# A change to a kernel

A Trainium2 kernel in raw Bass. Each change is traced through the code before it is run; then its result is given, and at the end why.

## The inputs

From the reference program:

~~~python
kernel_name = 'mk_conv_preact_d4_conv_nchw256_3a5a90'
~~~

The reference program's inputs, by name, type and shape:

~~~text
x: float32 [2, 256, 56, 56]
L0_conv_qkv_w: float32 [768, 256]
L0_conv_qkv_b: float32 [768]
L0_conv_proj_w: float32 [256, 256]
L0_conv_proj_b: float32 [256]
L0_conv_relative_bias: float32 [169, 8]
L1_conv_kernel: float32 [4, 4]
L2_conv_cfc: float32 [256, 2]
L2_conv_theta_w: float32 [128, 256]
L2_conv_theta_b: float32 [128]
L2_conv_phi_w: float32 [128, 256]
L2_conv_phi_b: float32 [128]
L2_conv_g_w: float32 [128, 256]
L2_conv_g_b: float32 [128]
L2_conv_out_w: float32 [256, 128]
L2_conv_out_b: float32 [256]
L3_conv_Wq: float32 [128, 256]
L3_conv_Wk: float32 [128, 256]
L3_conv_Wv: float32 [128, 256]
L3_conv_Wo: float32 [256, 128]
L3_conv_base_w: float32 [1, 1]
L3_conv_spline_w: float32 [1, 1, 8]
L3_conv_spline_scaler: float32 [1, 1]
~~~

## The kernel

This version passes the check below. Parts that the changes do not touch are left out, as marked.

~~~python
from contextlib import ExitStack, contextmanager
import numpy as np
import concourse.bass as bass
from concourse import mybir
F32 = mybir.dt.float32
ALU = mybir.AluOpType
ACT = mybir.ActivationFunctionType
AX = mybir.AxisListType
P = 128
B = 2
HALVES = 2
UNITS = B * HALVES
IMG = 56
L = IMG * IMG
CHUNK = 8 * IMG
CHUNKS = L // CHUNK
GN_EPS = 1e-5
WS = 7
GRID = IMG - WS + 1
KEYS = WS * WS
HEADS0 = 8
HD0 = 32
TILE = 2 * IMG
TILES = L // TILE
DY_STEP = 356
DX_STEP = 51
WIN = 4
COLS = (WS + 1) * WS * WIN
# ... lines 29 to 33 left out
PAIR_W = 104
ONEHOT_OFF = 147
BIAS_ROWS = GRID + IMG + 2 * (TILES - 1)
ONEHOT_W = ONEHOT_OFF + BIAS_ROWS + 36
BIAS_ROW = (WS * WIN + 6 * WIN) * HEADS0
# ... lines 39 to 44 left out
SUB = HALF // 4
KNOT_H = 2.4
KNOT_IN, KNOT_OUT = 1.2, 3.6
W_QKV, W_PROJ, W_THETA, W_PHI, W_G, W_OUT, W_Q3, W_K3, W_V3, W_O3, W_BLOCKS = \
# ... lines 49 to 67 left out
def window_mask():
# ... lines 69 to 71 left out
    for t in range(TILES):
        row = 2 * t + p // IMG
        for w in range(WIN):
            place = 2 * t + 50 * (p // IMG) + col - KEYS * w
# ... lines 76 to 95 left out
            def _(sp):
                for s in made:
                    sp.sem_clear(s)
class OnChip:
    pass
def conv_preact_kernel(nc, x, qkv_w, qkv_b, proj_w, proj_b, rel_bias, fir, cfc, theta_w, theta_b,
                       phi_w, phi_b, g_w, g_b, out_w, out_b, wq3, wk3, wv3, wo3, base_w, spline_w,
                       spline_scaler, mask_dram, spline_m, out):
    with ExitStack() as ctx:
        def sb(name, shape):
            return ctx.enter_context(nc.sbuf_tensor(name, shape, F32))
        m = OnChip()
        m.X = sb("X", [P, UNITS, L])
        m.WT = sb("WT", [P, W_BLOCKS, P])
# ... lines 110 to 114 left out
        m.qkvb = sb("qkvb", [P, 6])
        m.pbias = sb("pbias", [P, HALVES])
        m.vbias = sb("vbias", [P, HALVES * P])
# ... lines 118 to 127 left out
        bias_dram = nc.dram_tensor("bias_rows_dram", (BIAS_ROWS, BIAS_ROW), F32, kind="Internal").ap()
# ... lines 129 to 137 left out
def opening(nc, m, a, bias_dram):
    with ExitStack() as st:
        sem = st.enter_context(signals(nc, "load"))
        wnat = st.enter_context(nc.sbuf_tensor("wnat", [P, W_BLOCKS, P], F32))
        turned = [st.enter_context(nc.psum_tensor(f"turned{i}", [P, 4, P], F32)) for i in range(2)]
        sb = lambda name, shape: st.enter_context(nc.sbuf_tensor(name, shape, F32))
# ... lines 144 to 148 left out
        rows = [sb(f"bias_rows{k}", [P, BIAS_ROW]) for k in range(2)]
# ... lines 150 to 158 left out
        with nc.Block() as block:
            @block.sync
            def _(sp):
                sp.dma_start(wnat[:, W_QKV:W_QKV + 12, :].rearrange("p (o i) c -> p o (i c)", o=6),
                             a["qkv_w"].rearrange("(o p) c -> p o c", p=P)).then_inc(qkv_loaded, 16)
                for u in range(UNITS):
                    sp.dma_start(m.X[:, u, :], a["x"][u // 2, (u % 2) * P:(u % 2 + 1) * P].rearrange("c h w -> c (h w)")).then_inc(x_loaded[u], 16)
# ... lines 166 to 170 left out
                for w, at in ((a["out_w"], W_OUT), (a["wo3"], W_O3)):
                    sp.dma_start(wnat[:, at:at + 2, :], w.rearrange("(o p) c -> p o c", p=P)).then_inc(w_loaded, 16)
                for k, (u0, nu) in enumerate(blocks0):
                    sp.wait_ge(copied, k + 1)
                    sp.dma_start(bias_dram[u0:u0 + nu, :], rows[k][0:nu, :]).then_inc(stored, 16)
                sp.wait_ge(stored, 32)
# ... lines 177 to 222 left out
            def _(pe):
                def turn(n):
# ... lines 225 to 235 left out
                for k, (u0, nu) in enumerate(blocks0):
                    def place(s):
                        return m.onehot[:, ONEHOT_OFF + u0 + s:ONEHOT_OFF + u0 + s + nu]
                    for dy in range(WS):
                        for w in range(WIN):
                            at = (dy * WIN + w) * HEADS0
                            pe.matmul(rp[k][0:nu, at:at + HEADS0], place(6 * dy - KEYS * w), m.rb[:, 3, 3, :], start=True, stop=True)
                    for w in range(WIN):
                        for side in range(2):
                            at = (WS * WIN + w * 6 + 3 * side) * HEADS0
# ... lines 246 to 254 left out
            def _(dve):
# ... lines 256 to 259 left out
                def keep(n):
                    dve.wait_ge(w_turned, n + 1)
                    dve.tensor_copy(m.WT[:, 4 * n:4 * n + 4, :], turned[n % 2][:, :, :]).then_inc(w_copied, 1)
# ... lines 263 to 276 left out
                for k, (u0, nu) in enumerate(blocks0):
                    dve.wait_ge(laid_out, k + 1)
                    dve.tensor_copy(rows[k][0:nu, :], rp[k][0:nu, 0:BIAS_ROW]).then_inc(copied, 1)
# ... lines 280 to 295 left out
def group_norm_stats(nc, m, tag):
    with ExitStack() as st:
        sem = st.enter_context(signals(nc, tag))
        sb = lambda name, shape: st.enter_context(nc.sbuf_tensor(name + tag, shape, F32))
# ... lines 300 to 308 left out
        chain, moments, grouped, var_ready, std_ready = (sem(n) for n in ("gn_chain", "gn_moments", "gn_grouped", "gn_var", "gn_std"))
# ... lines 310 to 341 left out
            def _(pe):
                pe.wait_ge(moments, 2)
                pe.matmul(gp[:, :], m.group[:, :], e2[:, :, :].rearrange("p u s -> p (u s)"), start=True, stop=True).then_inc(grouped, 1)
            @block.scalar
            def _(act):
                act.wait_ge(var_ready, 1)
                act.activation(gstd[:, :], geps[:, :], ACT.Sqrt).then_inc(std_ready, 1)
                act.wait_ge(std_ready, 1)
def attention0(nc, m, b, mask_dram, bias_dram):
    scale = float(HD0) ** -0.5
    with ExitStack() as outer:
        keep = lambda name, shape: outer.enter_context(nc.sbuf_tensor(f"{name}_{b}", shape, F32))
        xn = keep("xn0", [P, HALVES, L])
# ... lines 355 to 363 stand in the diff
        sem = st.enter_context(signals(nc, f"p0_{b}"))
        qp = [st.enter_context(nc.psum_tensor(f"qp{i}_{b}", [P, 8, IMG], F32)) for i in range(4)]
        normed, cleared, q_made, q_placed, qb_ready = (sem(n) for n in ("xn_ready", "cleared", "q_made", "q_placed", "qb_ready"))
        with nc.Block() as block:
            @block.vector
            def _(dve):
                u = HALVES * b
                dve.tensor_scalar(xn[:, 0, :], m.X[:, u, :], m.rstd[:, u:u + 1], m.nbias[:, u:u + 1], ALU.mult, ALU.add).then_inc(normed, 1)
                dve.tensor_scalar(qb[:, :], m.qkvb[:, 0:2], scale, None, ALU.mult).then_inc(qb_ready, 1)
                dve.wait_ge(qb_ready, 1)
            @block.gpsimd
            def _(pool):
                pool.memset(Q[:, :, GRID * GRID:PAIR0 + 6], 0.0).then_inc(cleared, 1)
                pool.memset(Q[:, :, CORNER0 - 6:CORNER0], 0.0).then_inc(cleared, 1)
                pool.memset(O[:, :, :], 0.0).then_inc(cleared, 1)
                pool.wait_ge(cleared, 3)
            @block.tensor
            def _(pe):
                pe.wait_ge(normed, HALVES)
                for n in range(HALVES * CHUNKS):
                    k, o = n // HALVES, n % HALVES
                    if n >= 4:
                        pe.wait_ge(q_placed, n - 3)
                    for i in range(HALVES):
                        mm = pe.matmul(qp[n % 4][:, :, :].rearrange("p r c -> p (r c)"), m.WT[:, W_QKV + 2 * o + i, :],
                                       xn[:, i, CHUNK * k:CHUNK * (k + 1)], start=(i == 0), stop=(i == HALVES - 1))
                    mm.then_inc(q_made, 1)
            @block.scalar
            def _(act):
                u = HALVES * b + 1
                act.activation(xn[:, 1, :], m.X[:, u, :], ACT.Identity, bias=m.nbias[:, u:u + 1], scale=m.rstd[:, u:u + 1]).then_inc(normed, 1)
                act.wait_ge(qb_ready, 1)
                act.wait_ge(cleared, 2)
                for n in range(HALVES * CHUNKS):
# ... lines 398 to 400 left out
                    def place(dst, rows, cols):
                        src = qp[n % 4][:, rows[0] - 8 * k:rows[1] - 8 * k, cols[0]:cols[1]]
                        placed[0] = act.activation(dst, src, ACT.Identity, bias=qb[:, o:o + 1], scale=scale)
                    def span(at, rows, row_step, cols):
                        return Q[:, o, at:at + rows * row_step].rearrange("p (r c) -> p r c", c=row_step)[:, :, 0:cols]
                    r0, r1 = max(3, 8 * k), min(53, 8 * k + 8)
                    place(span((r0 - 3) * GRID, r1 - r0, GRID, GRID), (r0, r1), (3, 53))
                    place(span(PAIR0 + 6 * (r0 - 3) + 3, r1 - r0, 6, 3), (r0, r1), (0, 3))
                    place(span(PAIR0 + 6 * (r0 - 2), r1 - r0, 6, 3), (r0, r1), (53, 56))
                    if k == 0:
                        place(span(EXTRA + DX_STEP, 3, DX_STEP, GRID), (0, 3), (3, 53))
                        place(span(CORNER0, 4, 3, 3), (0, 4), (0, 3))
                        place(span(CORNER0 + 12, 4, 3, 3), (0, 4), (53, 56))
                    if k == CHUNKS - 1:
                        place(span(EXTRA + 4 * DX_STEP + BOTTOM_SHIFT, 3, DX_STEP, GRID), (53, 56), (3, 53))
                        place(span(CORNER0 + 24, 4, 3, 3), (52, 56), (0, 3))
# ... lines 417 to 423 stand in the diff
        ps = lambda name, shape: st.enter_context(nc.psum_tensor(f"{name}_{b}", shape, F32))
        xt = [sb(f"xt{r}", [P, HALVES, TILE]) for r in range(2)]
        qt = [sb(f"qt{r}", [P, HALVES, COLS]) for r in range(2)]
        kt = [sb(f"kt{r}", [P, HALVES, TILE]) for r in range(2)]
        vt = [sb(f"vt{r}", [TILE, HALVES * P]) for r in range(2)]
        rows = [sb(f"rows{r}", [TILE, BIAS_ROW]) for r in range(2)]
        mask = [sb(f"mask{r}", [TILE, COLS]) for r in range(2)]
        bias = [sb(f"bias{r}", [TILE, 4, HALVES, COLS]) for r in range(2)]
        A = [sb(f"A{r}", [TILE, 4, HALVES, COLS]) for r in range(2)]
        kvp = [ps(f"kvp{r}", [P, 512]) for r in range(2)]
        scp = ps("scp", [P, 4, 512])
        op = ps("op", [P, 512])
        xt_ready, qt_ready, kv_ready, bias_ready, scores_made, o_made, o_added, bias_zeroed = (
# ... lines 437 to 443 stand in the diff
                for k in (1, 2):
                    front(eng, 2 * i + k, k % 2, i + k // 2)
                    back(eng, 2 * i + (k - 1), (k - 1) % 2, i)
            front(eng, TILES - 1, 1, TILES // 2 - 1)
            back(eng, TILES - 2, 0, TILES // 2 - 1)
            back(eng, TILES - 1, 1, TILES // 2 - 1)
        def nothing(eng, t, r, turn):
            pass
        def block_cols(view, t):
            return bass.AP(view.tensor, view.offset + 2 * t, [view.ap[0], [DY_STEP, WS + 1], [DX_STEP, WS], [1, WIN]])
        def fixed_cols(view):
            return view.rearrange("p (y x w) -> p y x w", y=WS + 1, x=WS)
        with nc.Block() as block:
            @block.sync
            def _(sp):
                def load(eng, t, r, turn):
                    eng.wait_ge(bias_ready, t + 1)
                    for q in range(2):
# ... lines 462 to 468 stand in the diff
                    eng.wait_ge(kv_made, t + 1)
                    eng.activation(xt[r][:, :, :], xn[:, :, bass.ds(TILE * t, TILE)], ACT.Copy).then_inc(xt_ready, 1)
                    eng.wait_ge(rows_loaded[r], 32 * (turn + 1))
                    eng.wait_ge(scores_added, t + 1)
                    for h in range(4):
                        for f in range(HALVES):
                            dst = bias[r][:, h, f, 0:WS * WS * WIN].rearrange("p (y x w) -> p y x w", y=WS, x=WS)
                            src = rows[r][:, 0:WS * WIN * HEADS0].rearrange("p (y w e) -> p y w e", y=WS, w=WIN)[:, :, :, 4 * f + h]
                            eng.activation(dst, src.unsqueeze(2).to_broadcast([TILE, WS, WS, WIN]), ACT.Copy)
                    for f in range(HALVES):
                        for w in range(WIN):
                            dst = bias[r][:, :, f, WS * WS * WIN:].rearrange("p h (x w) -> p h x w", w=WIN)[:, :, 1:WS, w]
                            at = WS * WIN * HEADS0 + w * 6 * HEADS0
                            src = rows[r][:, at:at + 6 * HEADS0].rearrange("p (s e) -> p e s", e=HEADS0)[:, 4 * f:4 * f + 4, :]
                            last = eng.activation(dst, src, ACT.Copy)
                    last.then_inc(bias_ready, 1)
# ... lines 485 to 487 left out
            def _(pool):
                def stage(eng, t, r, turn):
                    eng.wait_ge(scores_added, t + 1)
                    for f in range(HALVES):
                        eng.tensor_copy(fixed_cols(qt[r][:, f, :]), block_cols(Q[:, f, :], t)).then_inc(qt_ready, 1)
                def apply_mask(eng, t, r, turn):
                    eng.wait_ge(mask_loaded[r], 16 * (turn + 1))
                    eng.wait_ge(scores_added, t + 3)
                    a = A[r][:, :, :, :].rearrange("p h f c -> p (h f) c")
                    eng.tensor_tensor(a, a, mask[r][:, :].unsqueeze(1).to_broadcast([TILE, 8, COLS]), ALU.mult).then_inc(masked, 1)
                pool.sem_inc(masked, 2)
                for r in range(2):
                    pool.memset(bias[r][:, :, :, WS * WS * WIN:].rearrange("p h f c -> p (h f) c"), 0.0).then_inc(bias_zeroed, 1)
                ramp(pool, stage, apply_mask)
            @block.tensor
            def _(pe):
                def front(eng, t, r, turn):
                    eng.wait_ge(xt_ready, t + 1)
                    eng.wait_ge(kv_ready, 3 * (t + 1))
# ... lines 507 to 513 left out
                    mm.then_inc(kv_made, 1)
                    eng.wait_ge(kv_ready, 3 * (t + 3))
                    eng.wait_ge(qt_ready, HALVES * (t + 1))
                    eng.wait_ge(scores_added, t + 2)
                    for f in range(HALVES):
                        for h in range(4):
                            rows = slice(HD0 * h, HD0 * (h + 1))
                            mm = eng.matmul(scp[0:TILE, h, f * COLS:(f + 1) * COLS], kt[r][rows, f, :], qt[r][rows, f, :], start=True, stop=True)
                    mm.then_inc(scores_made, 1)
                def back(eng, t, r, turn):
                    eng.wait_ge(masked, t + 3)
                    eng.wait_ge(o_added, HALVES * (t + 1))
                    for f in range(HALVES):
                        for h in range(4):
                            rows = slice(HD0 * h, HD0 * (h + 1))
                            mm = eng.matmul(op[rows, f * COLS:(f + 1) * COLS], vt[r][:, f * P + HD0 * h:f * P + HD0 * (h + 1)],
                                            A[r][:, h, f, :], start=True, stop=True)
                    mm.then_inc(o_made, 1)
                pe.sem_inc(kv_made, 2)
                ramp(pe, front, back)
            @block.vector
# ... lines 535 to 540 stand in the diff
                    eng.wait_ge(scores_made, t + 1)
                    eng.wait_ge(bias_ready, t + 3)
                    eng.tensor_tensor(A[r][:, :, :, :].rearrange("p h f c -> p h (f c)"), scp[0:TILE, :, 0:HALVES * COLS],
                                      bias[r][:, :, :, :].rearrange("p h f c -> p h (f c)"), ALU.add).then_inc(scores_added, 1)
                def back(eng, t, r, turn):
                    eng.wait_ge(o_made, t + 1)
                    eng.wait_ge(o_added, HALVES * (t + 1))
                    for f in range(HALVES):
                        dst = block_cols(O[:, f, :], t)
                        eng.tensor_tensor(dst, dst, fixed_cols(op[:, f * COLS:(f + 1) * COLS]), ALU.add).then_inc(o_added, 1)
                dve.sem_inc(kv_ready, 6)
                dve.sem_inc(scores_added, 2)
                dve.sem_inc(o_added, HALVES)
# ... lines 554 to 560 stand in the diff
        ps = lambda name, shape: st.enter_context(nc.psum_tensor(f"{name}_{b}", shape, F32))
# ... lines 562 to 580 stand in the diff
        steps += [[0, 1], [2, 3]]
        corner = lambda s: s >= pairs
# ... lines 583 to 598 stand in the diff
                    pool.memset(rows[:, :, :, :, :].rearrange("p f w h q -> p (f w h q)"), 0.0).then_inc(q_zeroed, 1)
                pool.memset(emask[:, :, :].rearrange("p s q -> p (s q)"), 1.0).then_inc(mask_made, 1)
                pool.wait_ge(mask_made, 1)
                pool.affine_select(out=emask[:, 0, :], in_=emask[:, 0, :], compare_op=ALU.is_ge, fill=0.0, base=KEYS - 1, pattern=[[0, 3]],
                                   channel_multiplier=-1).then_inc(mask_made, 1)
                pool.affine_select(out=emask[:, 1, :], in_=emask[:, 1, :], compare_op=ALU.is_ge, fill=0.0, base=-(IMG - 1), pattern=[[0, 3]],
                                   channel_multiplier=1).then_inc(mask_made, 1)
            @block.scalar
            def _(act):
                def spread_queries():
                    for h in range(4):
                        rows = slice(HD0 * h, HD0 * (h + 1))
                        act.activation(qe[rows, :, :, h, :], Q[rows, :, PAIR0 + 6:PAIR0 + 6 + 6 * WINDOWS].rearrange("p f (n q) -> p f n q", q=6),
# ... lines 612 to 625 stand in the diff
                    act.wait_ge(o_made, s + 1)
# ... lines 627 to 637 stand in the diff
                for side in range(2):
                    at = ONEHOT_OFF - (IMG - 1) * side
                    c0 = 4 - 4 * side
                    mm = pe.matmul(sp_[0][0:PAIR_W, 24 * side:24 * side + 24], m.onehot[:, at:at + PAIR_W], m.rb[:, 3, c0:c0 + 3, :], start=True, stop=True)
                for c in range(4):
                    r0, c0 = 3 * (c // 2), 4 * (c % 2)
# ... lines 644 to 695 stand in the diff
            def _(dve):
                dve.wait_ge(eb_made, 1)
                dve.tensor_copy(ebias[:, :, :, :], sp_[0][0:PAIR_W, 0:48].rearrange("p (q f h) -> p f h q", q=6, f=HALVES)).then_inc(eb_ready, 1)
                for c in range(4):
                    src = sp_[1][0:KEYS, 96 * c:96 * c + 96].rearrange("p (q f h) -> p f h q", q=12, f=HALVES)
# ... lines 701 to 734 stand in the diff
        yp = [st.enter_context(nc.psum_tensor(f"yp{i}_{b}", [P, 512], F32)) for i in range(8)]
        y_made, y_added = sem("y_made"), sem("y_added")
        slots = EXTRA + DX_STEP
        spans = [(500 * k, 500) for k in range(5)] + [(slots, 314), (PAIR0 + 6, 294), (CORNER0, 48)]
        with nc.Block() as block:
            @block.tensor
            def _(pe):
                for n in range(2 * len(spans)):
                    f, (at, w) = n % 2, spans[n // 2]
                    if n >= 8:
                        pe.wait_ge(y_added, n - 7)
                    for i in range(HALVES):
                        mm = pe.matmul(yp[n % 8][:, 0:w], m.WT[:, W_PROJ + 2 * f + i, :], O[:, i, at:at + w], start=(i == 0), stop=(i == 1))
                    mm.then_inc(y_made, 1)
            @block.vector
            def _(dve):
                for n in range(2 * len(spans)):
# ... lines 752 to 755 left out
                    last = [None]
# ... lines 757 to 772 left out
                    last[0].then_inc(y_added, 1)
                dve.wait_ge(y_added, 2 * len(spans))
def blur1(nc, m):
# ... lines 776 to 780 left out
    with ExitStack() as st:
        sem = st.enter_context(signals(nc, "blur"))
# ... lines 783 to 785 left out
        cleared, padded, tapped, diag_ready, pe_summed, added = (
            sem(n) for n in ("pad_cleared", "padded", "tapped", "diag_ready", "pe_summed", "unit_added"))
        with nc.Block() as block:
            @block.gpsimd
            def _(pool):
                for r in range(2):
                    pool.memset(pad[r][:, :, :], 0.0).then_inc(cleared, 1)
            @block.scalar
            def _(act):
                for u in range(UNITS):
                    act.wait_ge(cleared, u % 2 + 1)
                    if u >= 2:
                        act.wait_ge(added, CHUNKS * (u - 1))
                    act.activation(pad[u % 2][:, PAD:PAD + IMG, PAD:PAD + IMG], m.X[:, u, :].rearrange("p (r c) -> p r c", c=IMG),
                                   ACT.Identity, bias=m.nbias[:, u:u + 1], scale=m.rstd[:, u:u + 1]).then_inc(padded, 1)
            @block.tensor
            def _(pe):
                pe.wait_ge(diag_ready, TAPS_PE)
                for u in range(UNITS):
                    pe.wait_ge(padded, u + 1)
                    for k in range(CHUNKS):
                        if u:
                            pe.wait_ge(added, CHUNKS * (u - 1) + k + 1)
                        for j, (a, b) in enumerate(places[:TAPS_PE]):
                            mm = pe.matmul(sums[k][:, 0:CHUNK], diag[j][:, :], pad[u % 2][:, a + 8 * k:a + 8 * (k + 1), b:b + IMG],
                                           start=(j == 0), stop=(j == TAPS_PE - 1))
                        mm.then_inc(pe_summed, 1)
# ... lines 813 to 852 left out
def attention2(nc, m):
    with ExitStack() as outer:
        keep = lambda name, shape: outer.enter_context(nc.sbuf_tensor(name, shape, F32))
# ... lines 856 to 866 left out
def channel_gate2(nc, m, gate_scale, gate_bias):
    with ExitStack() as st:
        sb = lambda name: st.enter_context(nc.sbuf_tensor(name, [P, UNITS], F32))
        mean, scaled, std, z, ez, r2, z0 = (sb("cg_" + n) for n in ("mean", "scaled", "std", "z", "ez", "r2", "z0"))
        sem = st.enter_context(signals(nc, "gate"))
        chain, var_ready, std_ready, z_ready, exp_ready = (sem(n) for n in ("chain", "var_ready", "std_ready", "z_ready", "exp_ready"))
# ... lines 873 to 876 left out
        with nc.Block() as block:
            @block.vector
            def _(dve):
# ... lines 880 to 888 left out
                dve.tensor_scalar(scaled[:, :], scaled[:, :], float(L) / (L - 1), 1e-5, ALU.mult, ALU.add).then_inc(var_ready, 1)
# ... lines 890 to 899 left out
            def _(act):
                act.wait_ge(var_ready, 1)
                act.activation(std[:, :], scaled[:, :], ACT.Sqrt).then_inc(std_ready, 1)
                act.wait_ge(z_ready, 1)
                act.activation(ez[:, :], z[:, :], ACT.Exp, scale=-1.0).then_inc(exp_ready, 1)
def project2(nc, m, b, theta, phi, gT, gate_scale, gate_bias):
    with ExitStack() as st:
        pp = [st.enter_context(nc.psum_tensor(f"pp{i}_{b}", [P, 512], F32)) for i in range(8)]
        sem = st.enter_context(signals(nc, f"p2_{b}"))
        s = st.enter_context(nc.sbuf_tensor(f"gated_{b}", [P, HALVES, L], F32))
        gated, made, kept_a, kept_v, with_s = (sem(n) for n in ("gated", "made", "kept_a", "kept_v", "with_s"))
        JOBS = 3 * CHUNKS
        with nc.Block() as block:
            @block.gpsimd
            def _(pool):
                pool.wait_ge(gated, HALVES)
                pool.memset(gT[0:P - TAIL2, KEY_TILES2 - 1, :], 0.0).then_inc(with_s, 1)
                for f in range(HALVES):
                    X = m.X[:, HALVES * b + f, :]
                    pool.tensor_tensor(X, X, s[:, f, :], ALU.add).then_inc(with_s, 1)
                pool.wait_ge(with_s, HALVES + 1)
            @block.vector
            def _(dve):
                for f in range(HALVES):
                    u = HALVES * b + f
                    dve.tensor_scalar(s[:, f, :], m.X[:, u, :], gate_scale[:, u:u + 1], gate_bias[:, u:u + 1], ALU.mult, ALU.add).then_inc(gated, 1)
                for k in range(CHUNKS):
                    low, tiles = (0, 4) if k < CHUNKS - 1 else (P - TAIL2, 1)
                    dve.wait_ge(made, 3 * k + 3)
                    dve.tensor_tensor(gT[low:P, 4 * k:4 * k + tiles, :], pp[(3 * k + 2) % 8][low:P, 0:P * tiles].rearrange("p (j c) -> p j c", j=tiles),
                                      m.gbias[low:P, :].unsqueeze(1).to_broadcast([P - low, tiles, P]), ALU.add).then_inc(kept_v, 1)
                dve.wait_ge(kept_v, CHUNKS)
            @block.scalar
            def _(act):
                for k in range(CHUNKS):
                    for j, dst in enumerate((theta, phi)):
                        act.wait_ge(made, 3 * k + j + 1)
                        act.activation(dst[:, CHUNK * k:CHUNK * (k + 1)], pp[(3 * k + j) % 8][:, 0:CHUNK], ACT.Identity, bias=m.bias2[:, j:j + 1]).then_inc(kept_a, 1)
                act.wait_ge(kept_a, 2 * CHUNKS)
            @block.tensor
            def _(pe):
                pe.wait_ge(gated, HALVES)
                for n in range(JOBS):
# ... lines 943 to 954 left out
                    else:
                        for q in range(4 if k < CHUNKS - 1 else 1):
                            at = min(P * (4 * k + q), L - P)
# ... lines 958 to 961 left out
def softmax2(nc, m, b, theta, phi, gT, nl):
# ... lines 963 to 970 left out
    with ExitStack() as st:
        sem = st.enter_context(signals(nc, f"a2_{b}"))
        sb = lambda name, shape: st.enter_context(nc.sbuf_tensor(f"a2_{name}_{b}", shape, F32))
        ps = lambda name, shape: st.enter_context(nc.psum_tensor(f"a2_{name}_{b}", shape, F32))
# ... lines 975 to 988 left out
        q_ready, s_made, s_copied, max_step, max_ready, exp_done, turned, copied_v, copied_a, pv_done, inv_ready, ones_set, spread_kept, share_made, shares_spread, o_placed = (
# ... lines 990 to 997 left out
        with nc.Block() as block:
            @block.gpsimd
            def _(pool):
                def stage_q(eng, u, r):
                    eng.wait_ge(s_made, 8 * (u + 1))
                    if halves(u) == 2:
                        eng.tensor_copy(q[r][:, :], theta[:, bass.ds(PAIR2 * u, PAIR2)]).then_inc(q_ready, 1)
                    else:
                        eng.tensor_copy(q[r][:, 0:P], theta[:, L - P:L]).then_inc(q_ready, 1)
                pool.memset(ones[:, :], 1.0).then_inc(ones_set, 1)
                pipeline(pool, TURNS2, [(stage_q, 0)])
            @block.tensor
            def _(pe):
                def scores(eng, u, r):
                    eng.wait_ge(q_ready, u + 1)
                    for h in range(halves(u)):
                        for g in range(4):
                            eng.wait_ge(s_copied, 8 * u + 4 * h + g + 1)
                            for j in range(2):
                                at = SUB2 * (2 * g + j)
                                mm = eng.matmul(scp[g % 2][:, j, 0:SUB2], q[r][:, P * h:P * (h + 1)], phi[:, at:at + SUB2], start=True, stop=True)
                            mm.then_inc(s_made, 1)
# ... lines 1020 to 1048 left out
            def _(dve):
# ... lines 1050 to 1067 left out
                def keep_spread(eng, u, r):
# ... lines 1069 to 1072 left out
                    place = nl[:, bass.ds(PAIR2 * u, PAIR2)] if halves(u) == 2 else nl[:, L - P:L]
# ... lines 1074 to 1092 left out
def project_out2(nc, m, b, nl):
    with ExitStack() as st:
        yp = [st.enter_context(nc.psum_tensor(f"y2p{i}_{b}", [P, 512], F32)) for i in range(8)]
        sem = st.enter_context(signals(nc, f"y2_{b}"))
# ... lines 1097 to 1099 left out
            def _(pe):
                for n in range(HALVES * CHUNKS):
                    f, k = n // CHUNKS, n % CHUNKS
                    if n >= 8:
                        pe.wait_ge(added, n - 7)
                    pe.matmul(yp[n % 8][:, 0:CHUNK], m.WT[:, W_OUT + f, :], nl[:, CHUNK * k:CHUNK * (k + 1)], start=True, stop=True).then_inc(made, 1)
            @block.vector
            def _(dve):
                for n in range(HALVES * CHUNKS):
                    f, k = n // CHUNKS, n % CHUNKS
                    dve.wait_ge(made, n + 1)
                    X = m.X[:, HALVES * b + f, CHUNK * k:CHUNK * (k + 1)]
                    dve.scalar_tensor_tensor(X, yp[n % 8][:, 0:CHUNK], m.bias2[:, 2 + f:3 + f], X, ALU.add, ALU.add).then_inc(added, 1)
                dve.wait_ge(added, HALVES * CHUNKS)
VW = 2 * HD3
# ... lines 1115 to 1147 left out
def attention3(nc, m, out):
    with ExitStack() as outer:
        keep = lambda name, shape: outer.enter_context(nc.sbuf_tensor(name, shape, F32))
        dram = lambda name, shape: nc.dram_tensor(name, shape, F32, kind="Internal").ap()
# ... lines 1152 to 1155 left out
        k.steps = [keep(f"diag_d{j + 1}", [P, P]) for j in range(2)]
# ... lines 1157 to 1159 left out
        k.v_dram = [dram(f"v3_dram{b}", (P, KEY_TILES3, 2 * V1)) for b in range(B)]
# ... lines 1161 to 1164 left out
def spline_constants3(nc, m, k):
    c = k.c
    with ExitStack() as st:
        prod = st.enter_context(nc.sbuf_tensor("sc_prod", [P, 8, 8], F32))
        scaled = st.enter_context(nc.sbuf_tensor("sc_scaled", [P, 8], F32))
        sem = st.enter_context(signals(nc, "sc"))
# ... lines 1171 to 1187 left out
def project3(nc, m, b, k3):
    scale = 1.0 / float(np.sqrt(HD3))
    with ExitStack() as st:
        sb = lambda name, shape: st.enter_context(nc.sbuf_tensor(f"{name}_{b}", shape, F32))
        xn = sb("xn3", [P, HALVES, L])
        Q, K = sb("Q3", [P, L]), sb("K3", [P, L])
        V = sb("V3", [P, KEY_TILES3, 2, V1])
        pp = [st.enter_context(nc.psum_tensor(f"p3p{i}_{b}", [P, 512], F32)) for i in range(8)]
        sem = st.enter_context(signals(nc, f"p3_{b}"))
        normed, made, kept_a, kept_v, ones_set, stored = (sem(n) for n in ("normed", "made", "kept_a", "kept_v", "ones_set", "stored"))
        JOBS = 3 * CHUNKS
        with nc.Block() as block:
            @block.gpsimd
            def _(pool):
                last = KEY_TILES3 - 1
                pool.memset(V[:, 0:last, :, VW:V1], 1.0).then_inc(ones_set, 1)
                pool.wait_ge(ones_set, 1)
                pool.memset(V[P - TAIL3:P, last, :, VW:V1], 1.0).then_inc(ones_set, 1)
                pool.wait_ge(ones_set, 2)
                pool.memset(V[0:P - TAIL3, last, :, :], 0.0).then_inc(ones_set, 1)
# ... lines 1208 to 1221 left out
            def _(dve):
                for f in range(HALVES):
                    u = HALVES * b + f
                    dve.tensor_scalar(xn[:, f, :], m.X[:, u, :], m.rstd[:, u:u + 1], m.nbias[:, u:u + 1], ALU.mult, ALU.add).then_inc(normed, 1)
                for k in range(CHUNKS):
                    dve.wait_ge(made, 3 * k + 3)
                    low, n = (0, 4) if k < CHUNKS3 - 1 else (P - TAIL3, 1)
                    dve.tensor_copy(V[low:P, 4 * k:4 * k + n, :, 0:VW],
                                    pp[(3 * k + 2) % 8][low:P, 0:P * n].rearrange("p (j h c) -> p j h c", j=n, h=2)).then_inc(kept_v, 1)
                dve.wait_ge(kept_v, CHUNKS)
            @block.scalar
            def _(act):
                for k in range(CHUNKS):
                    for j, dst in enumerate((Q, K)):
                        act.wait_ge(made, 3 * k + j + 1)
                        act.activation(dst[:, CHUNK * k:CHUNK * (k + 1)], pp[(3 * k + j) % 8][:, 0:CHUNK], ACT.Copy, scale=(scale, 1.0)[j]).then_inc(kept_a, 1)
                act.wait_ge(kept_a, 2 * CHUNKS)
            @block.tensor
            def _(pe):
                pe.wait_ge(normed, HALVES)
                for n in range(JOBS):
# ... lines 1243 to 1254 left out
                    else:
                        for q, tile in enumerate(tiles3(k)):
                            at = first_key3(tile)
# ... lines 1258 to 1261 left out
def kan_attention3(nc, m, k3, out):
    QUART = L // 4
    c, half_base, linear, steps = k3.c, k3.half_base, k3.linear, k3.steps
    with ExitStack() as st:
        sem = st.enter_context(signals(nc, "a3"))
        sb = lambda name, shape: st.enter_context(nc.sbuf_tensor(f"a3_{name}", shape, F32))
        ps = lambda name, shape: st.enter_context(nc.psum_tensor(f"a3_{name}", shape, F32))
        K = [sb(f"K{r}", [P, 4, SUB]) for r in range(2)]
# ... lines 1270 to 1286 left out
        scp = ps("scores", [P, 2, 512])
# ... lines 1288 to 1301 left out
        with nc.Block() as block:
            @block.sync
            def _(sp):
                def load_pair(p):
                    bb, pair = p // 2, p % 2
                    rows = k3.k_dram[bb][VW * pair:VW * (pair + 1), :].rearrange("p (g j c) -> p g j c", g=4, j=2)
# ... lines 1308 to 1559 left out
                def place(eng, t, r, p):
                    eng.wait_ge(inverted, t + 1)
                    eng.wait_ge(heads_folded, t + 1)
                    for h in range(2):
                        rows, cols = slice(QT3 * h, QT3 * (h + 1)), slice(HD3 * h, HD3 * (h + 1))
                        eng.activation(by_query[rows, cols], op[rows, cols], ACT.Copy, scale=rinv[rows, :]).then_inc(placed, 1)
# ... lines 1566 to 1607 left out
~~~

## The check

Each version is built for the chip and then run in the instruction-level simulator with its race detector on. The run must end, and the outputs must be finite and agree with the reference within bounds. A version can fail by a data race, a semaphore race, a deadlock, NaN or inf, wrong values, a read of memory that it has not written, or a refusal by the build. The simulator fills memory that was never written with NaN and refuses most reads of bytes that still belong to an earlier tile.

## Change 1, to the kernel above

~~~diff
--- before.py
+++ after.py
@@ -355,9 +355,10 @@
         Q = keep("Q0", [P, HALVES, QCOLS])
         O = keep("O0", [P, HALVES, QCOLS])
         qb = keep("qb0", [P, HALVES])
+        v_dram = nc.dram_tensor(f"v0_dram{b}", (L, HALVES * P), F32, kind="Internal").ap()
         project_queries0(nc, m, b, xn, Q, O, qb, scale)
-        row_pairs0(nc, m, b, xn, Q, O, mask_dram, bias_dram)
-        border0(nc, m, b, xn, Q, O)
+        row_pairs0(nc, m, b, xn, Q, O, mask_dram, bias_dram, v_dram)
+        border0(nc, m, b, xn, Q, O, v_dram)
         project_out0(nc, m, b, O)
 def project_queries0(nc, m, b, xn, Q, O, qb, scale):
     with ExitStack() as st:
@@ -417,7 +418,7 @@
                         place(span(CORNER0 + 36, 4, 3, 3), (52, 56), (53, 56))
                     placed[0].then_inc(q_placed, 1)
                 act.wait_ge(q_placed, HALVES * CHUNKS)
-def row_pairs0(nc, m, b, xn, Q, O, mask_dram, bias_dram):
+def row_pairs0(nc, m, b, xn, Q, O, mask_dram, bias_dram, v_dram):
     with ExitStack() as st:
         sem = st.enter_context(signals(nc, f"a0_{b}"))
         sb = lambda name, shape: st.enter_context(nc.sbuf_tensor(f"{name}_{b}", shape, F32))
@@ -437,7 +438,7 @@
             sem(n) for n in ("xt_ready", "qt_ready", "kv_ready", "bias_ready", "scores_made", "o_made", "o_added", "bias_zeroed"))
         rows_loaded = [sem(f"rows_loaded{r}") for r in range(2)]
         mask_loaded = [sem(f"mask_loaded{r}") for r in range(2)]
-        kv_made, scores_added, masked = (sem(n) for n in ("kv_made", "scores_added", "masked"))
+        kv_made, scores_added, masked, kv_saved = (sem(n) for n in ("kv_made", "scores_added", "masked", "kv_saved"))
         def ramp(eng, front, back):
             front(eng, 0, 0, 0)
             with eng.Fori(0, (TILES - 2) // 2) as i:
@@ -462,7 +463,13 @@
                         eng.dma_start(rows[r][q * IMG:(q + 1) * IMG, :], bias_dram[bass.ds(2 * t + GRID * q, IMG), :]).then_inc(rows_loaded[r], 16)
                     eng.wait_ge(masked, t + 1)
                     eng.dma_start(mask[r][:, :], mask_dram[bass.ds(t, 1)].rearrange("t p c -> p (t c)")).then_inc(mask_loaded[r], 16)
-                ramp(sp, load, nothing)
+                def save(eng, t, r, turn):
+                    eng.wait_ge(kv_ready, 3 * (t + 3))
+                    eng.dma_start(xn[:, :, bass.ds(TILE * t, TILE)], kt[r][:, :, :]).then_inc(kv_saved, 16)
+                    eng.dma_start(v_dram[bass.ds(TILE * t, TILE), :], vt[r][:, :]).then_inc(kv_saved, 16)
+                sp.sem_inc(kv_saved, 64)
+                ramp(sp, load, save)
+                sp.wait_ge(kv_saved, 32 * (TILES + 2))
             @block.scalar
             def _(act):
                 def stage(eng, t, r, turn):
@@ -535,6 +542,7 @@
             def _(dve):
                 def front(eng, t, r, turn):
                     eng.wait_ge(kv_made, t + 3)
+                    eng.wait_ge(kv_saved, 32 * (t + 1))
                     for f in range(HALVES):
                         eng.tensor_scalar(kt[r][:, f, :], kvp[r][:, f * TILE:(f + 1) * TILE], m.qkvb[:, 2 + f:3 + f], None, ALU.add).then_inc(kv_ready, 1)
                     eng.tensor_tensor(vt[r][:, :], kvp[r][0:TILE, 2 * TILE:2 * TILE + 2 * P], m.vbias[0:TILE, :], ALU.add).then_inc(kv_ready, 1)
@@ -554,7 +562,8 @@
                 dve.sem_inc(bias_ready, 2)
                 ramp(dve, front, back)
                 dve.wait_ge(o_added, HALVES * (TILES + 1))
-def border0(nc, m, b, xn, Q, O):
+VALUES0 = 10
+def border0(nc, m, b, K, Q, O, v_dram):
     with ExitStack() as st:
         sem = st.enter_context(signals(nc, f"a0_{b}"))
         sb = lambda name, shape: st.enter_context(nc.sbuf_tensor(f"{name}_{b}", shape, F32))
@@ -562,19 +571,17 @@
         WINDOWS = WS * WS
         qe = sb("qe", [P, HALVES, WINDOWS, 4, 6])
         qc = sb("qc", [P, HALVES, 4, 4, 12])
-        ke = [sb(f"ke{r}", [P, HALVES, 2, PAIR_W]) for r in range(2)]
-        ve = [sb(f"ve{r}", [PAIR_W, 2, HALVES * P]) for r in range(2)]
-        ae = [sb(f"ae{r}", [PAIR_W, 2, HALVES, 48]) for r in range(2)]
+        ve = [sb(f"ve{r}", [PAIR_W, 2, HALVES * P]) for r in range(VALUES0)]
+        ae = [sb(f"ae{r}", [PAIR_W, 2, HALVES, 48]) for r in range(3)]
         emask = sb("emask", [PAIR_W, 2, 3])
         ebias = sb("ebias", [PAIR_W, HALVES, 4, 6])
         cbias = sb("cbias", [KEYS, 4, HALVES, 4, 12])
-        kp = [ps(f"kpe{r}", [P, 512]) for r in range(2)]
-        vp = [ps(f"vpe{r}", [P, 2, HALVES * P]) for r in range(2)]
-        sp_ = [ps(f"spe{r}", [P, 512]) for r in range(2)]
-        op = [ps(f"ope{r}", [P, 512]) for r in range(2)]
-        q_zeroed, eb_made, eb_ready, mask_made, qe_ready, k_made, v_made, ke_ready, ve_ready, s_made, s_taken, a_ready, o_made, o_placed = (
-            sem("e_" + n) for n in ("q_zeroed", "eb_made", "eb_ready", "mask_made", "qe_ready", "k_made", "v_made", "ke_ready",
-                                    "ve_ready", "s_made", "s_taken", "a_ready", "o_made", "o_placed"))
+        sp_ = [ps(f"spe{r}", [P, 512]) for r in range(3)]
+        op = [ps(f"ope{r}", [P, 512]) for r in range(3)]
+        q_zeroed, eb_made, eb_ready, mask_made, qe_ready, s_made, s_taken, a_ready, o_made, o_placed = (
+            sem("e_" + n) for n in ("q_zeroed", "eb_made", "eb_ready", "mask_made", "qe_ready",
+                                    "s_made", "s_taken", "a_ready", "o_made", "o_placed"))
+        v_loaded = [sem(f"e_v_loaded{r}") for r in range(VALUES0)]
         first_pixel = lambda j: 48 * IMG + 1 - 6 * IMG * (j // WS) - (IMG - 1) * (j % WS)
         steps = [[j for j in (2 * k, 2 * k + 1) if j < WINDOWS] for k in range(WINDOWS // 2 + 1)]
         pairs = len(steps)
@@ -583,16 +590,20 @@
         width = lambda s: KEYS if corner(s) else PAIR_W
         queries = lambda s: 12 if corner(s) else 6
         pixel = lambda s, n: CORNER_PIX[steps[s][n]] if corner(s) else first_pixel(steps[s][n])
-        slot = lambda s, n: n if corner(s) else len(steps[s]) - 1 - n
-        def keys(s, i):
-            at = [pixel(s, n) for n in range(len(steps[s]))]
-            low = min(at)
-            view = xn[:, i, low:low + 1]
-            return bass.AP(view.tensor, view.offset, [view.ap[0], [max(at) - low, len(at)], [1, width(s)]])
-        k_bank = lambda s, f: kp[s % 2][:, 2 * PAIR_W * f:2 * PAIR_W * f + len(steps[s]) * width(s)]
-        o_bank = lambda s: op[s % 2][:, 0:HALVES * len(steps[s]) * queries(s)].rearrange("p (f w q) -> p f w q", f=HALVES, q=queries(s))
-        s_bank = lambda s: sp_[s % 2][0:width(s), 0:len(steps[s]) * HALVES * 4 * queries(s)].rearrange("p (w f q) -> p w f q", f=HALVES, q=4 * queries(s))
+        o_bank = lambda s: op[s % 3][:, 0:HALVES * len(steps[s]) * queries(s)].rearrange("p (f w q) -> p f w q", f=HALVES, q=queries(s))
+        s_bank = lambda s: sp_[s % 3][0:width(s), 0:len(steps[s]) * HALVES * 4 * queries(s)].rearrange("p (w f q) -> p w f q", f=HALVES, q=4 * queries(s))
         with nc.Block() as block:
+            @block.sync
+            def _(sp):
+                for s in range(len(steps)):
+                    r = s % VALUES0
+                    if s >= VALUES0:
+                        sp.wait_ge(o_made, s - VALUES0 + 1)
+                    for n in range(len(steps[s])):
+                        at = pixel(s, n)
+                        sp.dma_start(ve[r][0:width(s), n, :], v_dram[at:at + width(s), :]).then_inc(v_loaded[r], 16 * (3 - len(steps[s])))
+                for r in range(VALUES0):
+                    sp.wait_ge(v_loaded[r], 32 * len(range(r, len(steps), VALUES0)))
             @block.gpsimd
             def _(pool):
                 for rows in (qe, qc):
@@ -612,14 +623,6 @@
                                        ACT.Copy).then_inc(qe_ready, 1)
                         act.activation(qc[rows, :, :, h, :], Q[rows, :, CORNER0:CORNER0 + 48].rearrange("p f (n q) -> p f n q", n=4),
                                        ACT.Copy).then_inc(qe_ready, 1)
-                def keep_k(s):
-                    act.wait_ge(k_made, s + 1)
-                    if s >= 2:
-                        act.wait_ge(s_made, s - 1)
-                    for f in range(HALVES):
-                        last = act.activation(ke[s % 2][:, f, :, :].rearrange("p w k -> p (w k)")[:, 0:len(steps[s]) * width(s)], k_bank(s, f),
-                                              ACT.Identity, bias=m.qkvb[:, 2 + f:3 + f])
-                    last.then_inc(ke_ready, 1)
                 def place(s):
                     nq, j = queries(s), steps[s][0]
                     at = CORNER0 + nq * j if corner(s) else PAIR0 + 6 + nq * j
@@ -627,11 +630,8 @@
                     act.activation(O[:, :, at:at + nq * len(steps[s])], o_bank(s).rearrange("p f w q -> p f (w q)"), ACT.Copy).then_inc(o_placed, 1)
                 act.wait_ge(q_zeroed, 2)
                 spread_queries()
-                for s in range(len(steps) + 2):
-                    if s < len(steps):
-                        keep_k(s)
-                    if s >= 2:
-                        place(s - 2)
+                for s in range(len(steps)):
+                    place(s)
                 act.wait_ge(o_placed, len(steps))
             @block.tensor
             def _(pe):
@@ -644,52 +644,33 @@
                     mm = pe.matmul(sp_[1][0:KEYS, 96 * c:96 * c + 96], m.onehot[:, ONEHOT_OFF:ONEHOT_OFF + KEYS],
                                    m.rb[:, r0:r0 + 4, c0:c0 + 3, :].rearrange("k a b h -> k a (b h)"), start=True, stop=True)
                 mm.then_inc(eb_made, 1)
-                def keys_values(s):
-                    if s >= 2:
-                        pe.wait_ge(ke_ready, s - 1)
-                        pe.wait_ge(ve_ready, s - 1)
-                    for f in range(HALVES):
-                        for i in range(HALVES):
-                            mm = pe.matmul(k_bank(s, f).rearrange("p (w k) -> p w k", k=width(s)), m.WT[:, W_QKV + 2 * (2 + f) + i, :], keys(s, i),
-                                           start=(i == 0), stop=(i == HALVES - 1))
-                    mm.then_inc(k_made, 1)
-                    for n in range(len(steps[s])):
-                        at = pixel(s, n)
-                        for i in range(HALVES):
-                            mm = pe.matmul(vp[s % 2][0:width(s), n, :], xn[:, i, at:at + width(s)], m.WT[:, W_QKV + 8 + i:W_QKV + 12:2, :],
-                                           start=(i == 0), stop=(i == HALVES - 1))
-                    mm.then_inc(v_made, 1)
                 def scores(s):
                     if s == 0:
                         pe.wait_ge(eb_ready, 5)
                         pe.wait_ge(qe_ready, 8)
-                    pe.wait_ge(ke_ready, s + 1)
-                    if s >= 2:
-                        pe.wait_ge(s_taken, s - 1)
+                    if s >= 3:
+                        pe.wait_ge(s_taken, s - 2)
                     for n, j in enumerate(steps[s]):
                         for f in range(HALVES):
-                            at = slot(s, n) * width(s)
-                            k = ke[s % 2][:, f, :, :].rearrange("p w k -> p (w k)")[:, at:at + width(s)]
-                            mm = pe.matmul(s_bank(s)[:, n, f, :], k, (qc if corner(s) else qe)[:, f, j, :, :].rearrange("p h q -> p (h q)"), start=True, stop=True)
+                            at = pixel(s, n)
+                            mm = pe.matmul(s_bank(s)[:, n, f, :], K[:, f, at:at + width(s)], (qc if corner(s) else qe)[:, f, j, :, :].rearrange("p h q -> p (h q)"), start=True, stop=True)
                     mm.then_inc(s_made, 1)
                 def outputs(s):
-                    pe.wait_ge(ve_ready, s + 1)
+                    pe.wait_ge(v_loaded[s % VALUES0], 32 * (s // VALUES0 + 1))
                     pe.wait_ge(a_ready, s + 1)
-                    if s >= 2:
-                        pe.wait_ge(o_placed, s - 1)
+                    if s >= 3:
+                        pe.wait_ge(o_placed, s - 2)
                     nq = queries(s)
                     for n in range(len(steps[s])):
                         for f in range(HALVES):
                             for h in range(4):
                                 rows = slice(HD0 * h, HD0 * (h + 1))
-                                mm = pe.matmul(o_bank(s)[rows, f, n, :], ve[s % 2][0:width(s), n, f * P + HD0 * h:f * P + HD0 * (h + 1)],
-                                               ae[s % 2][0:width(s), n, f, nq * h:nq * (h + 1)], start=True, stop=True)
+                                mm = pe.matmul(o_bank(s)[rows, f, n, :], ve[s % VALUES0][0:width(s), n, f * P + HD0 * h:f * P + HD0 * (h + 1)],
+                                               ae[s % 3][0:width(s), n, f, nq * h:nq * (h + 1)], start=True, stop=True)
                     mm.then_inc(o_made, 1)
                 for s in range(len(steps) + 2):
                     if s < len(steps):
-                        keys_values(s)
-                    if 1 <= s <= len(steps):
-                        scores(s - 1)
+                        scores(s)
                     if s >= 2:
                         outputs(s - 2)
             @block.vector
@@ -701,34 +682,26 @@
                     dve.tensor_copy(cbias[:, c, :, :, :], src).then_inc(eb_ready, 1)
                 dve.wait_ge(eb_ready, 5)
                 dve.wait_ge(mask_made, 3)
-                def keep_v(s):
-                    n, w = len(steps[s]), width(s)
-                    dve.wait_ge(v_made, s + 1)
-                    if s >= 2:
-                        dve.wait_ge(o_made, s - 1)
-                    dve.tensor_tensor(ve[s % 2][0:w, 0:n, :], vp[s % 2][0:w, 0:n, :], m.vbias[0:w, :].unsqueeze(1).to_broadcast([w, n, HALVES * P]),
-                                      ALU.add).then_inc(ve_ready, 1)
                 def add_bias(s):
                     n = len(steps[s])
                     dve.wait_ge(s_made, s + 1)
+                    if s >= 3:
+                        dve.wait_ge(o_made, s - 2)
                     if corner(s):
                         c = steps[s][0]
-                        dve.tensor_tensor(ae[s % 2][0:KEYS, :, :, :], s_bank(s),
+                        dve.tensor_tensor(ae[s % 3][0:KEYS, :, :, :], s_bank(s),
                                           cbias[:, c:c + 2, :, :, :].rearrange("p c f h q -> p c f (h q)"), ALU.add).then_inc(a_ready, 1)
                         dve.sem_inc(s_taken, 1)
                         return
-                    a = ae[s % 2][:, 0:n, :, 0:24]
+                    a = ae[s % 3][:, 0:n, :, 0:24]
                     dve.tensor_tensor(a.rearrange("p w f (h q) -> p (w f) h q", q=6), s_bank(s).rearrange("p w f (h q) -> p (w f) h q", q=6),
                                       emask[:, :, :].rearrange("p s q -> p (s q)").unsqueeze(1).unsqueeze(1).to_broadcast([PAIR_W, n * HALVES, 4, 6]),
                                       ALU.mult).then_inc(s_taken, 1)
                     dve.wait_ge(s_taken, s + 1)
                     dve.tensor_tensor(a, a, ebias[:, :, :, :].rearrange("p f h q -> p f (h q)").unsqueeze(1).to_broadcast([PAIR_W, n, HALVES, 24]),
                                       ALU.add).then_inc(a_ready, 1)
-                for s in range(len(steps) + 1):
-                    if s < len(steps):
-                        keep_v(s)
-                    if s >= 1:
-                        add_bias(s - 1)
+                for s in range(len(steps)):
+                    add_bias(s)
 def project_out0(nc, m, b, O):
     with ExitStack() as st:
         sem = st.enter_context(signals(nc, f"p0_{b}"))
~~~

### Trace

1. Hunks in order.
- `attention0`: adds `v_dram`, an Internal DRAM tensor (3136, 256), passed to `row_pairs0` and `border0`.
- `row_pairs0`: new semaphore `kv_saved`. SP gains `save`, which writes `kt[r]` into `xn` at tile t and `vt[r]` into `v_dram`. SP adds 64 first and waits for 32*(TILES+2) at the end.
- DVE `front`: new wait `kv_saved >= 32*(t+1)`.
- `border0`: `ke`, `kp`, `vp` and their semaphores go. `ve` becomes 10 slots; `ae`, `sp_` and `op` become 3. `v_loaded[10]` is new.
- SP gains a loader of `ve` from `v_dram`. `keep_k`, `keys_values` and `keep_v` go.
- PE scores read K (`xn`) directly at `pixel(s, n)`. The pipeline offsets change.

2. `attention0`. Who writes `v_dram`? Only `save` does: tiles 0..27 of 112 rows, so rows 0..3135. The name carries b, so the two batches do not share it. Shapes agree: `v_dram` slice [112, 256] against `vt[r]` [TILE, 256].

3. Does `save` overwrite pixels of `xn` that are still needed? ScalarE reads tile t in `eng.activation(xt[r]..., xn[...ds(TILE*t,TILE)], ACT.Copy).then_inc(xt_ready, 1)`. PE waits `xt_ready t+1` before `kv_made`, DVE waits `kv_made t+3`, then raises `kv_ready`, and SP waits `kv_ready >= 3*(t+3)`. That is 6 + 3*(t+1), all three DVE writes of tile t. The read of `xn` tile t is thus before the DMA write, and other tiles have disjoint columns. The DMA has partitions in dim 0 on both sides, with f and column as later steps inside the row, which is legal.

4. Can the new waits cycle? SP runs load(0), load(1), save(0), load(2), save(1), and so on. DVE front(2) wants save(0), which wants load(1) past `bias_ready >= 2` and `masked >= 2` (both preset), and `kv_ready >= 9`, given by front(0). DVE front(3) wants save(1), behind load(2), whose waits `bias_ready >= 3` and `masked >= 3` need only tile 0. Tile 0 is masked after `scores_added >= 3`, set inside front(0). At middle t, front(t) wants save(t-2), behind load(t-1), which needs tile t-3 masked; Pool has its inputs by front(t-3). No cycle appears.

5. Does `kv_saved >= 32*(t+1)` mean that save(t-2) has landed? Numbers: preset 64; each save adds two completions of 16. All of saves 0..t-2 give 64 + 32*(t-1) = 32*(t+1). The arithmetic is right if only those saves can have contributed. For t = 2 the wait is 96: 64 plus both DMAs of save(0).

6. Can save(t-1) be in flight at that wait? For t = 2, save(1) needs load(2) passed (`bias_ready >= 3`, `masked >= 3`) and `kv_ready >= 12`. DVE front(1) supplies `kv_ready` 12 after `kv_saved >= 64`, which is the preset alone. DVE then adds scores of tile 1 and, in back(0), waits `o_made >= 1`. PE's back(0) waited `masked >= 3`. So by DVE's wait in front(2) all conditions for SP to issue save(1) hold. SP never waits on `kv_saved` between saves. Four DMAs (two of save(0), two of save(1)) can therefore be outstanding on one semaphore.

7. Then 96 can be reached with, for example, one DMA of save(0) and one of save(1), or with partial counts of each. The Trainium skill's page on DMA says that completion is not FIFO per issuing engine, and that two DMAs in flight sharing one semaphore let a wait pass before the earlier one has landed. The queue being SP's alone gives no order. What else might order it? `kt[0]` is next written by `eng.tensor_scalar(kt[r][:, f, :], ...)` in front(2), directly after this wait; its other wait, `kv_made >= 5`, says nothing about SP's DMAs. So the write may meet the read of `kt[0]` or `vt[0]` by save(0).

8. Middle and last trips. For t = 14 the wait is 480 = 64 + 32*13; saves 12 and 13 can both be pending. For t = 27 the wait is 896, with saves 25 and 26 pending. The final wait, 32*30 = 960 = 64 + 32*28, is the full total and is unambiguous. The intermediate waits are not. `rows_loaded[r]`, `mask_loaded[r]` and the new `v_loaded[r]` are split per slot; `kv_saved` is not.

9. The preset `sp.sem_inc(kv_saved, 64)` also meets the rule on the same page that a DMA semaphore must be 0 at first DMA use. What the check does with that is not stated; it adds doubt of its own.

10. `border0` loader. There are 25 pair steps (the last is [48]) plus 2 corner steps, so 27. A two-entry step adds 16 twice; step 24 adds 16*(3-1) = 32 once. `outputs(s)` waits 32*(s//10+1). Slot 0 holds s = 0, 10, 20, final 96; slot 7 holds 7 and 17, final 64. Refill of slot r waits `o_made >= s-9`, that is outputs(s-10), itself behind the slot's full count. Here only one round per semaphore is in flight, so this one closes.

11. Pixels: `first_pixel(0)` = 2689, +104 = 2793; `first_pixel(48)` = 343. Both lie inside 3136. `CORNER_PIX` is left out. K and V bytes there were written by saves 0..27, fenced by SP's wait for 960 and the end of the block. K already has its bias from `m.qkvb[:, 2+f:3+f]`, and `vt` has `m.vbias`, so dropping the border's adds is sound.

12. Three-deep rings. scores(3) waits `s_taken >= 1`; scores(26) waits 24, all from real DVE completions, so the trailing `dve.sem_inc(s_taken, 1)` of corner steps is never relied upon. add_bias(3) waits `o_made >= 1`, given by outputs(0) at PE trip 2, before scores(3). outputs(3) waits `o_placed >= 1`. `sp_[0]` and `sp_[1]` hold the bias tables until `eb_ready >= 5`, waited in scores(0). No deadlock and no overwrite.

13. Space. Border per partition: `ve` 20480, `ae` 2304, `qe` 9408, `qc` 1536, `cbias` 1536, plus little, about 35.5 KB. `row_pairs0` holds about 43 KB over the same outer tiles and fits. PSUM falls to 6 banks.

14. Weighing. The border rewrite traces clean. The fault lies in DVE's `kv_saved` wait, which increments of a later save can meet, from t = 2 onwards. It is a possibility of ordering rather than a wrong sum, so values would probably come right in a plain run; the race detector is what should catch it. The ambiguity in the semaphore is met at the wait, before the dependent write to `kt[r]`, so a semaphore race is forecast ahead of a data race. The remaining doubt is whether the detector treats DMAs of one queue as ordered.

Verdict before the run: it fails with a semaphore race (chance of passing: 27 in 100).

### Result

The version failed with a semaphore race.

~~~text
SemaphoreRace: DVE (I-1042) waits for semaphore $140 kv_saved_a0_0 >= 96, which can be met by SP (I-577) (incremented it to 80), SP (I-582) (incremented it to 96) and also by SP (I-615) (incremented it to 112), SP (I-620) (incremented it to 128): on hardware the wait may pass after either.
~~~

## Trying a fix

Steps 5 to 7 found it: DVE (I-1042) waits for kv_saved_a0_0 >= 96, met by SP's I-577 and I-582 for save(0), or with I-615 and I-620 for save(1). A repair needs one semaphore per slot, counted by turn; the preset of step 9 then goes too.

~~~diff
--- before.py
+++ after.py
@@ -439,5 +439,6 @@
         rows_loaded = [sem(f"rows_loaded{r}") for r in range(2)]
         mask_loaded = [sem(f"mask_loaded{r}") for r in range(2)]
-        kv_made, scores_added, masked, kv_saved = (sem(n) for n in ("kv_made", "scores_added", "masked", "kv_saved"))
+        kv_saved = [sem(f"kv_saved{r}") for r in range(2)]
+        kv_made, scores_added, masked = (sem(n) for n in ("kv_made", "scores_added", "masked"))
         def ramp(eng, front, back):
             front(eng, 0, 0, 0)
@@ -466,9 +467,9 @@
                 def save(eng, t, r, turn):
                     eng.wait_ge(kv_ready, 3 * (t + 3))
-                    eng.dma_start(xn[:, :, bass.ds(TILE * t, TILE)], kt[r][:, :, :]).then_inc(kv_saved, 16)
-                    eng.dma_start(v_dram[bass.ds(TILE * t, TILE), :], vt[r][:, :]).then_inc(kv_saved, 16)
-                sp.sem_inc(kv_saved, 64)
+                    eng.dma_start(xn[:, :, bass.ds(TILE * t, TILE)], kt[r][:, :, :]).then_inc(kv_saved[r], 16)
+                    eng.dma_start(v_dram[bass.ds(TILE * t, TILE), :], vt[r][:, :]).then_inc(kv_saved[r], 16)
                 ramp(sp, load, save)
-                sp.wait_ge(kv_saved, 32 * (TILES + 2))
+                for r in range(2):
+                    sp.wait_ge(kv_saved[r], 32 * (TILES // 2))
             @block.scalar
             def _(act):
@@ -543,5 +544,5 @@
                 def front(eng, t, r, turn):
                     eng.wait_ge(kv_made, t + 3)
-                    eng.wait_ge(kv_saved, 32 * (t + 1))
+                    eng.wait_ge(kv_saved[r], 32 * turn)
                     for f in range(HALVES):
                         eng.tensor_scalar(kt[r][:, f, :], kvp[r][:, f * TILE:(f + 1) * TILE], m.qkvb[:, 2 + f:3 + f], None, ALU.add).then_inc(kv_ready, 1)
~~~

On slot r, front at a given turn waits 32 * turn, exactly the earlier saves of that slot. The next save there needs kv_ready from this same front, so its increments follow the wait. Fourteen saves per slot give the final 448. New is a wait for zero at turn 0, which should pass at once. The border has not yet been reached by the run and could hide a second fault, though its counts trace clean. Chance of passing: 85 in 100.

The patched version passed the check.

The pass confirms the per-slot counts and the wait for zero; nothing was run on a chip. The patch cures the fault and gives up no overlap that the count meant to allow. "A repair needs one semaphore per slot" says too much: holding SP before the next `save` until the previous one has landed would also do, with more order. The border passed along with it, though no run tested its hunks alone.

## Why change 1 failed

The deciding rule is in the Trainium skill's DMA page: completion is not FIFO per issuing engine, and DMAs in flight that share a semaphore fill each other's count. On a chip, engines that finish early could fill the count while a slow one still reads `kt[0]` or `vt[0]`, which `front(2)` then rewrites (not run). Before the change no DMA read these tiles: `border0` made its keys and values anew.

The trace in hindsight. The forecast was right, and by the real cause; steps 5 to 7 decided it. Recounted: 480 at t = 14, 896 at t = 27, 960 at the end, slot 0 at 96, slot 7 at 64, pixels 2689 and 343, about 35.5 KB and 43 KB. The result settles step 14's doubt: the checker does not treat DMAs of one queue as ordered for this count. On step 9, the failing run counted from 64 to 80 without objecting to the preset; the skill page has a rule that a DMA semaphore be 0 at first use, and the patched version meets that rule for `kv_saved`. Step 11 left `CORNER_PIX` open; the patched version uses the same pixels and passes.

To carry over. When a two-slot ring gains a DMA that drains each slot, check at every intermediate wait whether the other slot's DMA can already be in flight on the same semaphore; a count that adds up is not enough unless the other DMA's increments are ordered after the wait, or after the increments that the wait counts.
